# A change to a kernel

A Trainium2 kernel in Tile for eight cores. Each change is traced through the code before it is run; then its result is given, and at the end why.

## The inputs

From the reference program:

~~~python
kernel_name = 'mk_adaln_d1_jaxref_r4_ba4b26'
~~~

The reference program's inputs, by name, type and shape, before any split over the cores:

~~~text
L0_attn_inputs: bfloat16 [8, 1024, 256]
L0_attn_w_in: bfloat16 [768, 256]
L0_attn_w_out: bfloat16 [256, 256]
L0_attn_b_out: bfloat16 [256]
L0_ffn_W_r: bfloat16 [256, 256]
L0_ffn_W_k: bfloat16 [256, 256]
L0_ffn_W_v: bfloat16 [256, 256]
L0_ffn_mu_r: bfloat16 [256]
L0_ffn_mu_k: bfloat16 [256]
L0_c: bfloat16 [8, 256]
L0_wmod: bfloat16 [256, 1536]
~~~

## The kernel

This version passes the check below.

~~~python
import concourse.bass as bass
import concourse.tile as tile
from concourse import mybir
from concourse.libnrt import ArmIdentity, get_dma_mask_from_physical, logical_to_physical_core_id
BF = mybir.dt.bfloat16
F32 = mybir.dt.float32
ALU = mybir.AluOpType
ACT = mybir.ActivationFunctionType
AX = ("core_a", "core_b", "hbm")
NB = 8
H, HD = 16, 16
EPS = 1e-5
def input_shard_spec():
    return {"L0_attn_inputs": (AX, None, None), "L0_c": (AX, None)}
def _target(arm):
    base = arm.logical - arm.logical % 8
    phys = logical_to_physical_core_id(base)
    return phys, ArmIdentity(phys, n=128).pa
def kernel(tc, ins, outs):
    nc = tc.nc
    x_d, w_in_d, w_out_d, b_out_d = (ins[k] for k in ("L0_attn_inputs", "L0_attn_w_in", "L0_attn_w_out", "L0_attn_b_out"))
    wr_d, wk_d, wv_d = ins["L0_ffn_W_r"], ins["L0_ffn_W_k"], ins["L0_ffn_W_v"]
    mur_d, muk_d, c_d, wmod_d = ins["L0_ffn_mu_r"], ins["L0_ffn_mu_k"], ins["L0_c"], ins["L0_wmod"]
    out_d = outs[0]
    RING = 2
    DVE_RATE, PE_RATE = 0.9, 0.32
    ACCS = 1
    LAG = 4
    import contextlib
    with contextlib.ExitStack() as st:
        cst = st.enter_context(tc.sbuf_pool(name="cst", bufs=1))
        wk = st.enter_context(tc.sbuf_pool(name="wk", bufs=8))
        pp = st.enter_context(tc.sbuf_pool(name="pp", bufs=LAG + 4))
        ps_s = st.enter_context(tc.psum_pool(name="ps_s", bufs=RING))
        ps_a = st.enter_context(tc.psum_pool(name="ps_a", bufs=ACCS))
        ps_m = st.enter_context(tc.psum_pool(name="ps_m", bufs=8 - ACCS - 2 * RING))
        st.enter_context(tc.manual_schedule())
        xs = cst.tile([128, NB, 256], BF, name="xs")
        xv = x_d[0, :, :].rearrange("(b p) d -> p b d", p=128)
        win = cst.tile([128, 6, 256], BF, name="win")
        wiv = w_in_d[:, :].rearrange("(k p) d -> p k d", p=128)
        wmod = cst.tile([128, 2, 1536], BF, name="wmod")
        wmv = wmod_d[:, :].rearrange("(k p) e -> p k e", p=128)
        ccol = cst.tile([128, 2], BF, name="ccol")
        bcol = cst.tile([128, 2], BF, name="bcol")
        mur = cst.tile([128, 2], BF, name="mur")
        muk = cst.tile([128, 2], BF, name="muk")
        wout = cst.tile([128, 2, 256], BF, name="wout")
        wr = cst.tile([128, 2, 256], BF, name="wr")
        wkk = cst.tile([128, 2, 256], BF, name="wkk")
        wv = cst.tile([128, 2, 256], BF, name="wv")
        nc.sync.dma_start(out=xs[:, 0:2, :], in_=xv[:, 0:2, :])
        nc.scalar.dma_start(out=ccol[:], in_=c_d[0, :].rearrange("(k p) -> p k", p=128))
        nc.sync.dma_start(out=win[:, 0:4, :], in_=wiv[:, 0:4, :])
        nc.sync.dma_start(out=wmod[:, :, 0:512], in_=wmv[:, :, 0:512])
        nc.sync.dma_start(out=win[:, 4:6, :], in_=wiv[:, 4:6, :])
        nc.sync.dma_start(out=xs[:, 2:4, :], in_=xv[:, 2:4, :])
        nc.sync.dma_start(out=wmod[:, :, 512:1536], in_=wmv[:, :, 512:1536])
        for t, d in ((bcol, b_out_d), (mur, mur_d), (muk, muk_d)):
            nc.sync.dma_start(out=t[:], in_=d[:].rearrange("(k p) -> p k", p=128))
        for t, d in ((wout, w_out_d), (wr, wr_d), (wkk, wk_d), (wv, wv_d)):
            nc.sync.dma_start(out=t[:], in_=d[:, :].rearrange("(k p) d -> p k d", p=128))
        nc.sync.dma_start(out=xs[:, 4:8, :], in_=xv[:, 4:8, :])
        onesb = cst.tile([128, 512], BF, name="onesb")
        nc.vector.memset(onesb[:], 1.0)
        ident = cst.tile([128, 128], BF, name="ident")
        nc.gpsimd.affine_select(out=ident[:], in_=onesb[:, 0:128], compare_op=ALU.is_equal, fill=0.0, base=0,
                                pattern=[[-1, 128]], channel_multiplier=1)
        neghalf = cst.tile([128, 4], F32, name="neghalf")
        nc.gpsimd.memset(neghalf[:], -0.5)
        hm8 = cst.tile([128, 8], F32, name="hm8")
        nc.gpsimd.memset(hm8[:], 0.25)
        nc.gpsimd.affine_select(out=hm8[:], in_=hm8[:], compare_op=ALU.is_ge, fill=0.0, base=0,
                                pattern=[[-16, 8]], channel_multiplier=1)
        nc.gpsimd.affine_select(out=hm8[:], in_=hm8[:], compare_op=ALU.is_ge, fill=0.0, base=15,
                                pattern=[[16, 8]], channel_multiplier=-1)
        hm = cst.tile([128, 4], F32, name="hm")
        nc.vector.tensor_tensor(out=hm[:], in0=hm8[:, 0:4], in1=hm8[:, 4:8], op=ALU.add)
        KT = cst.tile([128, 2, 1024], BF, name="KT")
        QM = cst.tile([128, 2, 2, 4, 128], BF, name="QM")
        QM8 = cst.tile([128, NB - 2, 2, 8, 128], BF, name="QM8")
        V = cst.tile([128, NB, H, HD + 1], BF, name="V")
        h2T = cst.tile([128, 2, 1026], BF, name="h2T")
        xb = cst.tile([128, NB, 256], BF, name="xb")
        y = cst.tile([128, NB, 256], BF, name="y")
        rec = cst.tile([128, NB, H], F32, name="rec")
        recv = cst.tile([128, 8, NB, 256], BF, name="recv")
        def warm(out, n):
            nc.tensor.matmul(out, lhsT=onesb[:, 0:128], rhs=onesb[:, 0:n], start=True, stop=True, skip_group_check=True)
        wu = ps_s.tile([128, 512], F32, name="wu", tag="S")
        for _ in range(6):
            warm(wu[:], 512)
        sil = cst.tile([128, 2, 2], BF, name="sil")
        def mod_col(out, m):
            for k in range(2):
                for s in range(2):
                    nc.tensor.matmul(out, lhsT=wmod[:, k, m * 128:(m + 1) * 128], rhs=sil[:, k, s:s + 1],
                                     start=(k + s == 0), stop=(k + s == 2))
        modT = cst.tile([128, 12], F32, name="modT")
        winT = cst.tile([128, 2, 768], BF, name="winT")
        def ln_stats(src, name):
            st6 = wk.tile([128, 6], F32, name=name + "st", tag=name + "st")
            nc.vector.bn_stats(out=st6[:], in_=src)
            mv = wk.tile([128, 2], F32, name=name + "mv", tag=name + "mv")
            nc.vector.bn_aggr(out=mv[:], in_=st6[:])
            ve = wk.tile([128, 1], F32, name=name + "ve", tag=name + "ve")
            nc.vector.tensor_scalar(out=ve[:], in0=mv[:, 1:2], scalar1=EPS, scalar2=None, op0=ALU.add)
            rs = wk.tile([128, 1], F32, name=name + "rs", tag=name + "rs")
            nc.gpsimd.tensor_tensor(out=rs[:], in0=ve[:], in1=neghalf[:, 0:1], op=ALU.pow)
            return mv[:, 0:1], rs[:]
        mv1 = cst.tile([128, NB, 2], F32, name="mv1")
        ve1 = cst.tile([128, NB], F32, name="ve1")
        rs1 = cst.tile([128, NB], F32, name="rs1")
        def ln1_moments(i):
            st6 = wk.tile([128, 6], F32, name="l1st", tag="l1st")
            nc.vector.bn_stats(out=st6[:], in_=xs[:, i, :])
            nc.vector.bn_aggr(out=mv1[:, i, :], in_=st6[:])
        def ln1_rstd(lo, hi):
            nc.vector.tensor_scalar(out=ve1[:, lo:hi], in0=mv1[:, lo:hi, 1], scalar1=EPS, scalar2=None, op0=ALU.add)
            nc.gpsimd.tensor_tensor(out=rs1[:, lo:hi], in0=ve1[:, lo:hi], in1=neghalf[:, 0:hi - lo], op=ALU.pow)
        def ln_apply(src, mv, rs, name):
            xn = wk.tile([128, 256], BF, name=name + "xn", tag=name + "xn")
            nc.vector.tensor_scalar(out=xn[:], in0=src, scalar1=mv, scalar2=rs, op0=ALU.subtract, op1=ALU.mult)
            return xn
        def to_T(xn, dst, sc, bi, name, act=False):
            pts = [ps_m.tile([128, 2, 128], BF, name=name, tag="m") for _ in range(2 if act else 1)] * (1 if act else 2)
            for k in range(2):
                nc.tensor.transpose(pts[k][:, k, :], xn[:, k * 128:(k + 1) * 128], ident[:])
            for k in range(2):
                if act and k == 0:
                    nc.scalar.activation(out=dst(k), in_=pts[k][:, k, :], func=ACT.Identity, scale=sc[:, k:k + 1], bias=bi[:, k:k + 1])
                else:
                    nc.vector.tensor_scalar(out=dst(k), in0=pts[k][:, k, :], scalar1=sc[:, k:k + 1], scalar2=bi[:, k:k + 1],
                                            op0=ALU.mult, op1=ALU.add)
        def prep(b, early=False):
            xn = []
            for i in (b, b + 1):
                xn.append(ln_apply(xs[:, i, :], mv1[:, i, 0:1], rs1[:, i:i + 1], "l1"))
                if not early and i == b:
                    yield 1, 0.26, 0
            yield 2, 0.64, 0.26
            hT = wk.tile([128, 2, 2, 128], BF, name="hT", tag="hT")
            pts = [ps_m.tile([128, 2, 2, 128], BF, name="phT", tag="m") for _ in range(2 if early else 1)] * (1 if early else 2)
            for k in range(2):
                for i in range(2):
                    nc.tensor.transpose(pts[k][:, k, i, :], xn[i][:, k * 128:(k + 1) * 128], ident[:])
            for k in range(2):
                sc, bi = modT[:, 2 + k:3 + k], modT[:, k:k + 1]
                if early and k == 0:
                    nc.scalar.activation(out=hT[:, k], in_=pts[k][:, k], func=ACT.Identity, scale=sc, bias=bi)
                else:
                    nc.vector.tensor_scalar(out=hT[:, k], in0=pts[k][:, k], scalar1=sc, scalar2=bi, op0=ALU.mult, op1=ALU.add)
            if early:
                yield
            else:
                yield 2, 0, 0.26
            tok = slice(b * 128, (b + 2) * 128)
            qk = []
            for s in range(2):
                pk = ps_m.tile([128, 2, 256], F32, name="pqk", tag="m")
                qk.append(pk)
                for g in range(2):
                    if not early and s + g:
                        yield 1, 0.6 * g, 0.26
                    for k in range(2):
                        nc.tensor.matmul(pk[:, g, :], lhsT=winT[:, k, s * 256 + g * 128:s * 256 + (g + 1) * 128],
                                         rhs=hT[:, k].rearrange("p b q -> p (b q)"), start=(k == 0), stop=(k == 1))
                if s == 0:
                    qT = wk.tile([128, 2, 256], BF, name="qT", tag="qT")
                    nc.vector.tensor_copy(out=qT[:], in_=pk[:])
                elif early:
                    nc.scalar.activation(out=KT[:, :, tok], in_=pk[:], func=ACT.Copy)
                else:
                    nc.vector.tensor_copy(out=KT[:, :, tok], in_=pk[:])
            q4 = qT[:].rearrange("p g (b q) -> p b g q", b=2)
            if early:
                nc.scalar.activation(out=QM[:, b:b + 2, :, 3, :], in_=q4, func=ACT.Copy, scale=hm[:, 3:4])
                for e in range(3):
                    nc.vector.tensor_scalar(out=QM[:, b:b + 2, :, e, :], in0=q4, scalar1=hm[:, e:e + 1], scalar2=None, op0=ALU.mult)
            else:
                for e in range(8):
                    if e % 2 == 0:
                        yield 1, 0.52, 0
                    nc.vector.tensor_scalar(out=QM8[:, b - 2:b, :, e, :], in0=q4, scalar1=hm8[:, e:e + 1], scalar2=None, op0=ALU.mult)
            yield 1, 0, 0.26
            pv = ps_m.tile([128, 2, 256], F32, name="pv", tag="m")
            for i in range(2):
                for k in range(2):
                    nc.tensor.matmul(pv[:, i, :], lhsT=hT[:, k, i, :], rhs=winT[:, k, 512:768], start=(k == 0), stop=(k == 1))
                if i == 0 and not early:
                    yield 1, 0.6, 0.26
            nc.vector.tensor_copy(out=V[:, b:b + 2, :, 0:HD], in_=pv[:].rearrange("p b (h d) -> p b h d", h=H))
        def ln1_late():
            for i in range(4, NB):
                ln1_moments(i)
                yield 1, 0.45, 0
            ln1_rstd(4, NB)
            yield 3, 0, 0
        W = {}
        gates = cst.tile([128, 4], F32, name="gates")
        mus = cst.tile([128, 8], F32, name="mus")
        bbc = cst.tile([128, 256], BF, name="bbc")
        def weights2():
            pm = ps_m.tile([128, 8], F32, name="pmod", tag="m")
            for m in range(4, 12):
                mod_col(pm[:, m - 4:m - 3], m)
                if m in (5, 7, 9):
                    yield 1, 0.07 * (m == 9), 0.2
            nc.vector.tensor_copy(out=modT[:, 4:12], in_=pm[:])
            yield 2, 0.85, 0
            nc.vector.tensor_scalar(out=modT[:, 8:10], in0=modT[:, 8:10], scalar1=1.0, scalar2=None, op0=ALU.add)
            sgs, abs_ = [], []
            for o, m, f in ((0, 4, 1.0), (2, 10, 0.5)):
                sg = cst.tile([128, 2], F32, name=f"sg{o}")
                nc.vector.tensor_scalar(out=sg[:], in0=modT[:, m:m + 2], scalar1=0.0, scalar2=2.0 * f, op0=ALU.is_ge, op1=ALU.mult)
                ab = cst.tile([128, 2], F32, name=f"ab{o}")
                nc.vector.tensor_scalar(out=ab[:], in0=modT[:, m:m + 2], scalar1=-1.0, scalar2=0.25, op0=ALU.mult, op1=ALU.max)
                sgs.append(sg), abs_.append(ab)
            for o, m, f in ((0, 4, 1.0), (2, 10, 0.5)):
                nc.vector.tensor_tensor(out=abs_[o // 2][:], in0=modT[:, m:m + 2], in1=abs_[o // 2][:], op=ALU.max)
            for o, m in ((0, mur), (4, muk)):
                nc.vector.tensor_copy(out=mus[:, o:o + 2], in_=m[:])
                nc.vector.tensor_scalar(out=mus[:, o + 2:o + 4], in0=m[:], scalar1=-1.0, scalar2=1.0, op0=ALU.mult, op1=ALU.add)
            for o, m, f in ((0, 4, 1.0), (2, 10, 0.5)):
                nc.vector.scalar_tensor_tensor(out=gates[:, o:o + 2], in0=sgs[o // 2][:], scalar=-f, in1=abs_[o // 2][:], op0=ALU.add, op1=ALU.mult)
            yield 1, 0.45, 0
            bg = cst.tile([128, 2], F32, name="bg")
            nc.vector.tensor_tensor(out=bg[:], in0=bcol[:], in1=gates[:, 0:2], op=ALU.mult)
            bls = []
            for k in range(2):
                bl = cst.tile([128, 128], BF, name=f"bl{k}")
                nc.vector.tensor_scalar(out=bl[:], in0=onesb[:, 0:128], scalar1=bg[:, k:k + 1], scalar2=None, op0=ALU.mult)
                bls.append(bl)
            yield 2, 0.33, 0.13
            pb = ps_m.tile([128, 256], F32, name="pb", tag="m")
            for k in range(2):
                nc.tensor.matmul(pb[:, k * 128:(k + 1) * 128], lhsT=bls[k][:], rhs=ident[:], start=True, stop=True)
            nc.vector.tensor_copy(out=bbc[:], in_=pb[:])
            yield 1, 0.4, 0
            def tr(src, name):
                pt = ps_m.tile([128, 2, 256], BF, name=name, tag="m")
                for k in range(2):
                    for e in range(2):
                        nc.tensor.transpose(pt[:, k, e * 128:(e + 1) * 128], src[:, e, k * 128:(k + 1) * 128], ident[:])
                return pt
            for src, o, name in ((wout, 0, "woT"), (wv, 2, "wvT")):
                g = cst.tile([128, 2, 256], BF, name=name + "g")
                for e in range(2):
                    nc.vector.tensor_scalar(out=g[:, e, :], in0=src[:, e, :], scalar1=gates[:, o + e:o + e + 1], scalar2=None, op0=ALU.mult)
                yield 1, 0.33, 0.26
                pt = tr(g, name + "p")
                t = cst.tile([128, 2, 256], BF, name=name)
                nc.vector.tensor_copy(out=t[:], in_=pt[:])
                W[name] = t
                yield 1, 0.4, 0
            for src, o, name in ((wkk, 4, "wkT"), (wr, 0, "wrT")):
                pt = tr(src, name + "p")
                W[name] = [cst.tile([128, 2, 256], BF, name=f"{name}{s}") for s in range(2)]
                for s in range(2):
                    for k in range(2):
                        nc.vector.tensor_scalar(out=W[name][s][:, k, :], in0=pt[:, k, :], scalar1=mus[:, o + 2 * s + k:o + 2 * s + k + 1], scalar2=None, op0=ALU.mult)
                yield 1, 1.03, 0.26
        A = {}
        def normalise(i, acc):
            nc.vector.reciprocal(out=rec[:, i, :], in_=acc[:, :, HD])
            A[i] = cst.tile([128, H, HD], BF, name=f"A{i}")
            nc.vector.tensor_tensor(out=A[i][:], in0=acc[:, :, 0:HD], in1=rec[:, i, :].unsqueeze(2).to_broadcast([128, H, HD]), op=ALU.mult)
        def post(i, tail=False):
            gap = 2 if i < 6 else 1
            pt = ps_m.tile([128, 2, 128], BF, name="paT", tag="m")
            Af = A[i][:].rearrange("p h d -> p (h d)")
            for k in range(2):
                nc.tensor.transpose(pt[:, k, :], Af[:, k * 128:(k + 1) * 128], ident[:])
            aT = wk.tile([128, 2, 128], BF, name="aT", tag="aT")
            nc.vector.tensor_copy(out=aT[:], in_=pt[:])
            for b in ([0, 1] if i == 0 else [i + 1] if i + 1 < NB else []):
                nc.gpsimd.tensor_tensor(out=xb[:, b, :], in0=xs[:, b, :], in1=bbc[:], op=ALU.add)
            yield gap, 0.34, 0.26
            po = ps_m.tile([128, 256], F32, name="po", tag="m")
            for k in range(2):
                nc.tensor.matmul(po[:], lhsT=aT[:, k, :], rhs=W["woT"][:, k, :], start=(k == 0), stop=(k == 1))
            x1 = wk.tile([128, 256], BF, name="x1", tag="x1")
            nc.vector.tensor_tensor(out=x1[:], in0=po[:], in1=xb[:, i, :], op=ALU.add)
            if not tail:
                yield 1, 0.5, 0
            stats = ln_stats(x1[:], "l2")
            yield 2, 0.26, 0
            xn = ln_apply(x1[:], *stats, "l2")
            yield gap, 0.5, 0.13
            o = 2 + i * 128
            to_T(xn, lambda k: h2T[:, k, o:o + 128], modT[:, 8:10], modT[:, 6:8], "ph2T", act=tail)
            pk = ps_m.tile([128, 2, 128], F32, name="pfk", tag="m")
            kr = wk.tile([128, 2, 128], BF, name="kr", tag="kr")
            k2 = wk.tile([128, 2, 128], BF, name="k2", tag="k2")
            for d in range(2):
                yield 1 if d else gap, 0.34 * d, 0.26
                n = 0
                for s in range(2):
                    for k in range(2):
                        nc.tensor.matmul(pk[:, d, :], lhsT=W["wkT"][s][:, k, d * 128:(d + 1) * 128], rhs=h2T[:, k, o - s:o - s + 128], start=(n == 0), stop=(n == 3))
                        n += 1
            nc.vector.tensor_scalar(out=kr[:], in0=pk[:], scalar1=0.0, scalar2=None, op0=ALU.max)
            nc.vector.tensor_tensor(out=k2[:], in0=kr[:], in1=kr[:], op=ALU.mult)
            pr = ps_m.tile([128, 256], F32, name="pfr", tag="m")
            n = 0
            for s in range(2):
                yield 1, 0, 0.26
                for k in range(2):
                    nc.tensor.matmul(pr[:], lhsT=h2T[:, k, o - s:o - s + 128], rhs=W["wrT"][s][:, k, :], start=(n == 0), stop=(n == 3))
                    n += 1
            t = wk.tile([128, 256], BF, name="t", tag="t")
            nc.scalar.activation(out=t[:], in_=pr[:], func=ACT.Tanh, scale=0.5)
            yield gap, 0.34, 0.26
            pv = ps_m.tile([128, 256], F32, name="pfv", tag="m")
            for d in range(2):
                nc.tensor.matmul(pv[:], lhsT=k2[:, d, :], rhs=W["wvT"][:, d, :], start=(d == 0), stop=(d == 1))
            u = wk.tile([128, 256], BF, name="u", tag="u")
            nc.vector.scalar_tensor_tensor(out=u[:], in0=t[:], scalar=1.0, in1=pv[:], op0=ALU.add, op1=ALU.mult)
            nc.vector.tensor_tensor(out=y[:, i, :], in0=x1[:], in1=u[:], op=ALU.add)
        ov = out_d[:, :, :].rearrange("r (b p) d -> p r b d", p=128)
        with tc.collective(replica_groups=[list(range(8))], shared_outs=[recv[:]], sems=NB) as cc:
            def send(i):
                for arm in tc.SwitchCoreId([mybir.EngineType.Pool, mybir.EngineType.SP], n=128):
                    phys, pa = _target(arm)
                    r = arm.logical % 8
                    if r:
                        cc.remote_dma(recv[:, r, i, :], y[:, i, :], remote_sem=cc.sems[i], pid=pa.pnc, routing_id=pa.rid,
                                      dma_engine_mask=get_dma_mask_from_physical(int(arm), phys))
                    else:
                        if i == 0:
                            cc.wait_entry_barrier(synchronizes=[recv[:]])
                        tot = 0
                        for q in range(int(arm) // 8 * 8, int(arm) // 8 * 8 + 8):
                            if q != int(arm):
                                tot += bin(get_dma_mask_from_physical(q, int(arm))).count("1")
                        cc.wait_inc(cc.sems[i], tot, acquire=[recv[:, 1:8, i, :]])
                        nc.sync.dma_start(out=ov[:, 0, i, :], in_=y[:, i, :])
                        nc.sync.dma_start(out=ov[:, 1:8, i, :], in_=recv[:, 1:8, i, :])
            units = [(i, j, g) for i in range(NB) for j in [i] + list(range(i)) for g in range(2)]
            N = len(units)
            first_of = {i: min(n for n, x in enumerate(units) if x[0] == i) for i in range(NB)}
            last_of = {i: max(n for n, x in enumerate(units) if x[0] == i) for i in range(NB)}
            acc = {}
            pend = {}
            def scores(n, whole=False):
                i, j, g = units[n]
                S = ps_s.tile([128, 2, 4, 128], F32, name="S", tag="S")
                for t in range(2):
                    b = 64 * t
                    if i < 2:
                        nc.tensor.matmul(S[:, t], lhsT=KT[b:b + 64, g, j * 128:(j + 1) * 128], rhs=QM[b:b + 64, i, g],
                                         start=True, stop=True, tile_position=(b, 0))
                    elif whole:
                        nc.tensor.matmul(S[:, t], lhsT=KT[:, g, j * 128:(j + 1) * 128], rhs=QM8[:, i - 2, g, 4 * t:4 * t + 4],
                                         start=True, stop=True)
                    else:
                        nc.tensor.matmul(S[:, t], lhsT=KT[b:b + 64, g, j * 128:(j + 1) * 128], rhs=QM8[b:b + 64, i - 2, g, 4 * t:4 * t + 4],
                                         start=True, stop=True, tile_position=(b, 0))
                P = pp.tile([128, 8, 128], BF, name="P", tag="P")
                nc.scalar.activation(out=P[:], in_=S[:].rearrange("p t e q -> p (t e) q"), func=ACT.Exp)
                if j == i:
                    nc.gpsimd.affine_select(out=P[:], in_=P[:], compare_op=ALU.is_ge, fill=0.0, base=0,
                                            pattern=[[0, 8], [1, 128]], channel_multiplier=-1)
                pend[n] = P
            def values(n):
                i, j, g = units[n]
                P = pend.pop(n)
                if n == first_of[i]:
                    acc[i] = ps_a.tile([128, H, HD + 1], F32, name="acc", tag="acc")
                for e in range(8):
                    h = g * 8 + e
                    nc.tensor.matmul(acc[i][:, h, :], lhsT=P[:, e, :], rhs=V[:, j, h, :],
                                     start=(n == first_of[i] and e == 0), stop=(n == last_of[i] and e == 7), skip_group_check=True)
                if n == last_of[i]:
                    normalise(i, acc.pop(i))
            ln1_moments(0)
            ln1_moments(1)
            ln1_rstd(0, 2)
            th = cst.tile([128, 2], F32, name="th")
            nc.scalar.activation(out=th[:], in_=ccol[:], func=ACT.Tanh, scale=0.5)
            ch = cst.tile([128, 2], F32, name="ch")
            nc.vector.tensor_scalar(out=ch[:], in0=ccol[:], scalar1=0.5, scalar2=None, op0=ALU.mult)
            silf = cst.tile([128, 2], F32, name="silf")
            nc.vector.scalar_tensor_tensor(out=silf[:], in0=th[:], scalar=1.0, in1=ch[:], op0=ALU.add, op1=ALU.mult)
            nc.vector.tensor_copy(out=sil[:, :, 0], in_=silf[:])
            nc.vector.tensor_tensor(out=sil[:, :, 1], in0=silf[:], in1=sil[:, :, 0], op=ALU.subtract)
            nc.gpsimd.memset(V[:, :, :, HD:HD + 1], 1.0)
            nc.gpsimd.memset(h2T[:, :, 0:2], 0.0)
            pT = ps_s.tile([128, 4, 256], BF, name="pwT", tag="S")
            for e in range(4):
                for k in range(2):
                    nc.tensor.transpose(pT[:, e, k * 128:(k + 1) * 128], win[:, e, k * 128:(k + 1) * 128], ident[:])
            nc.scalar.activation(out=winT[:, :, 0:256].rearrange("p k (e f) -> p e k f", e=2),
                                 in_=pT[:, 0:2, :].rearrange("p e (k f) -> p e k f", k=2), func=ACT.Copy)
            wu = ps_s.tile([128, 512], F32, name="wu", tag="S")
            p01 = prep(0, True)
            next(p01)
            nc.vector.tensor_copy(out=winT[:, :, 256:512].rearrange("p k (e f) -> p e k f", e=2),
                                  in_=pT[:, 2:4, :].rearrange("p e (k f) -> p e k f", k=2))
            pm = ps_m.tile([128, 4], F32, name="pmod", tag="m")
            for m in range(4):
                mod_col(pm[:, m:m + 1], m)
            nc.vector.tensor_copy(out=modT[:, 0:2], in_=pm[:, 0:2])
            nc.vector.tensor_scalar(out=modT[:, 2:4], in0=pm[:, 2:4], scalar1=1.0, scalar2=None, op0=ALU.add)
            next(p01)
            ln1_moments(2)
            ln1_moments(3)
            ln1_rstd(2, 4)
            next(p01)
            pT2 = ps_m.tile([128, 2, 256], BF, name="pwT2", tag="m")
            for e in range(2):
                for k in range(2):
                    nc.tensor.transpose(pT2[:, e, k * 128:(k + 1) * 128], win[:, 4 + e, k * 128:(k + 1) * 128], ident[:])
            scores(0)
            scores(1)
            nc.vector.tensor_copy(out=winT[:, :, 512:768].rearrange("p k (e f) -> p e k f", e=2),
                                  in_=pT2[:].rearrange("p e (k f) -> p e k f", k=2))
            p23 = prep(2)
            next(p23)
            next(p23)
            for _ in p01:
                pass
            class Side:
                def __init__(self, name, gen, at, dve=0.3, pe=0.0):
                    self.name, self.gen, self.at, self.dve, self.pe = name, gen, at, dve, pe
            side = []
            done = {"p0"}
            sends = []
            credit = [1.2, 0.6]
            pe_used = [0]
            todo, hold = [], [0]
            def advance(x, now):
                credit[0] -= x.dve
                credit[1] -= x.pe
                pe_used[0] += x.pe
                try:
                    w, x.dve, x.pe = next(x.gen)
                    x.at = now + w
                except StopIteration:
                    side.remove(x)
                    done.add(x.name)
                    if x.name[0] == "o":
                        sends.append((now + 3, int(x.name[1:])))
            def step(now):
                for x in list(side):
                    if x.at <= now and (x.name[0] != "o" or "w" in done) and (x.name[0] != "p" or x.name == "p2" or "l" in done) and (x.name == "p4" or credit[0] > 0 and (x.pe == 0 or credit[1] > 0)):
                        advance(x, now)
            def flush_sends(now):
                for x in list(sends):
                    if x[0] <= now:
                        send(x[1])
                        sends.remove(x)
            for name, gen, at in (("l", ln1_late(), 3), ("p4", prep(4), 8), ("w", weights2(), 8), ("p6", prep(6), 24)):
                side.append(Side(name, gen, at))
            n = 2
            while n < N + LAG:
                fast = n < 14 or n > 46
                credit[0] = min(credit[0] + (1.3 if fast else DVE_RATE), 1.3)
                credit[1] = min(credit[1] + (0.6 if fast else PE_RATE), 0.6)
                for _ in range({2: 1, 3: 2, 4: 3, 5: 3, 6: 2, 7: 2}.get(n, 0)):
                    next(p23, None)
                if n < N:
                    i = units[n][0]
                    while i > 3 and f"p{i // 2 * 2}" not in done:
                        advance([x for x in side if x.name == f"p{i // 2 * 2}"][0], n)
                if n >= LAG:
                    todo.append(n - LAG)
                if n == N + LAG - 1:
                    hold[0] = 0
                if hold[0] > 0:
                    hold[0] -= 1
                else:
                    for _ in range(2 if n < N else 9):
                        if not todo or hold[0] > 0:
                            break
                        m = todo.pop(0)
                        values(m)
                        if m == last_of[units[m][0]]:
                            credit[0] -= 0.5
                            side.append(Side(f"o{units[m][0]}", post(units[m][0], units[m][0] == NB - 1), n + 1, 0.2, 0.13))
                            hold[0] = 1
                pe_used[0] = 0
                step(n)
                if n < N:
                    scores(n, pe_used[0] < 0.2)
                flush_sends(n)
                n += 1
            while side or sends:
                credit[:] = 9.0, 9.0
                step(n)
                flush_sends(n)
                n += 1
~~~

## The check

Each version is built for the chip and then run in the instruction-level simulator with its race detector on. The run must end, and the outputs must be finite and agree with the reference within bounds. A version can fail by a data race, a semaphore race, a deadlock, NaN or inf, wrong values, a read of memory that it has not written, or a refusal by the build. The simulator fills memory that was never written with NaN and refuses most reads of bytes that still belong to an earlier tile. Tile gives a tile its slot at its first write; tiles of one tag take their slots in the order in which the code first writes them, while other ready work may be reordered; a deadlock over slots is found when the kernel is built. The race detector takes semaphore waits and drains, with what follows from them, as order. Queue order serves between TensorE's matmuls and transposes, except in the row-tile case below; on another engine it does not order a compute instruction's write after an earlier compute instruction's read, whatever the distance. It also counts as data races, when nothing orders them, two engines on one PSUM bank and 32-partition quadrant, reads included; two matmuls from different row tiles of one tiling mode into one bank and quadrant; and two Pool instructions in which different Q7 cores both read or both write the same 16 partitions, the cores being counted from each operand's start partition. A wait on an engine's compute instruction covers its earlier compute instructions. Most reads of SBUF or PSUM bytes last written under another tensor's name are refused, padding included.

## Change 1, to the kernel above

~~~diff
--- before.py
+++ after.py
@@ -85,6 +85,9 @@
         y = cst.tile([128, NB, 256], BF, name="y")
         rec = cst.tile([128, NB, H], F32, name="rec")
         recv = cst.tile([128, 8, NB, 256], BF, name="recv")
+        flag = cst.tile([1, 16], F32, name="flag")
+        flags = cst.tile([1, 8, 16], F32, name="flags")
+        flagi = cst.tile([1, 1], mybir.dt.int32, name="flagi")
         def warm(out, n):
             nc.tensor.matmul(out, lhsT=onesb[:, 0:128], rhs=onesb[:, 0:n], start=True, stop=True, skip_group_check=True)
         wu = ps_s.tile([128, 512], F32, name="wu", tag="S")
@@ -263,7 +266,7 @@
         A = {}
         def normalise(i, acc):
             nc.vector.reciprocal(out=rec[:, i, :], in_=acc[:, :, HD])
-            A[i] = cst.tile([128, H, HD], BF, name=f"A{i}")
+            A[i] = wk.tile([128, H, HD], BF, name="A", tag="A")
             nc.vector.tensor_tensor(out=A[i][:], in0=acc[:, :, 0:HD], in1=rec[:, i, :].unsqueeze(2).to_broadcast([128, H, HD]), op=ALU.mult)
         def post(i, tail=False):
             gap = 2 if i < 6 else 1
@@ -318,8 +321,8 @@
             nc.vector.scalar_tensor_tensor(out=u[:], in0=t[:], scalar=1.0, in1=pv[:], op0=ALU.add, op1=ALU.mult)
             nc.vector.tensor_tensor(out=y[:, i, :], in0=x1[:], in1=u[:], op=ALU.add)
         ov = out_d[:, :, :].rearrange("r (b p) d -> p r b d", p=128)
-        with tc.collective(replica_groups=[list(range(8))], shared_outs=[recv[:]], sems=NB) as cc:
-            def send(i):
+        with tc.collective(replica_groups=[list(range(8))], shared_outs=[recv[:], flags[:]], sems=NB + 1) as cc:
+            def send(i, cc=cc):
                 for arm in tc.SwitchCoreId([mybir.EngineType.Pool, mybir.EngineType.SP], n=128):
                     phys, pa = _target(arm)
                     r = arm.logical % 8
@@ -336,6 +339,24 @@
                         cc.wait_inc(cc.sems[i], tot, acquire=[recv[:, 1:8, i, :]])
                         nc.sync.dma_start(out=ov[:, 0, i, :], in_=y[:, i, :])
                         nc.sync.dma_start(out=ov[:, 1:8, i, :], in_=recv[:, 1:8, i, :])
+            ext = cst.tile([128, 4], F32, name="ext")
+            def extremes(part):
+                r = rec[:, 0:NB - 1, :] if part == 0 else rec[:, NB - 1, :]
+                r = r.rearrange("p b h -> p (b h)") if part == 0 else r
+                nc.vector.tensor_reduce(out=ext[:, part:part + 1], in_=r, op=ALU.max, axis=mybir.AxisListType.X)
+                nc.vector.tensor_reduce(out=ext[:, 2 + part:3 + part], in_=r, op=ALU.min, axis=mybir.AxisListType.X)
+            def tell():
+                extremes(1)
+                low = wk.tile([128, 2], F32, name="low", tag="low")
+                nc.vector.tensor_scalar(out=low[:], in0=ext[:, 2:4], scalar1=1e-25, scalar2=None, op0=ALU.is_lt)
+                bad = wk.tile([128, 2], BF, name="bad", tag="bad")
+                nc.vector.scalar_tensor_tensor(out=bad[:], in0=ext[:, 0:2], scalar=1e25, in1=low[:], op0=ALU.is_gt, op1=ALU.add)
+                yield 1, 0.1, 0.1
+                pf = ps_m.tile([1, 16], F32, name="pflag", tag="m")
+                for k in range(2):
+                    nc.tensor.matmul(pf[:], lhsT=bad[:, k:k + 1], rhs=onesb[:, 0:16], start=(k == 0), stop=(k == 1))
+                nc.vector.tensor_copy(out=flag[:], in_=pf[:])
+                cc.remote_dma_broadcast_einops(flags[:], flag[:], remote_sem=cc.sems[NB], repeat="R p f -> S p R f")
             units = [(i, j, g) for i in range(NB) for j in [i] + list(range(i)) for g in range(2)]
             N = len(units)
             first_of = {i: min(n for n, x in enumerate(units) if x[0] == i) for i in range(NB)}
@@ -477,6 +498,8 @@
                         values(m)
                         if m == last_of[units[m][0]]:
                             credit[0] -= 0.5
+                            if units[m][0] == NB - 1:
+                                side.append(Side("t", tell(), n, 0.2, 0.13))
                             side.append(Side(f"o{units[m][0]}", post(units[m][0], units[m][0] == NB - 1), n + 1, 0.2, 0.13))
                             hold[0] = 1
                 pe_used[0] = 0
@@ -485,8 +508,72 @@
                     scores(n, pe_used[0] < 0.2)
                 flush_sends(n)
                 n += 1
+            extremes(0)
             while side or sends:
                 credit[:] = 9.0, 9.0
                 step(n)
                 flush_sends(n)
                 n += 1
+            cc.wait_inc(cc.sems[NB], 16, acquire=[flags[:]])
+        worst = wk.tile([1, 1], F32, name="worst", tag="worst")
+        nc.vector.tensor_reduce(out=worst[:], in_=flags[:].rearrange("p r f -> p (r f)"), op=ALU.max, axis=mybir.AxisListType.X)
+        nc.vector.tensor_copy(out=flagi[:], in_=worst[:])
+        unsafe = nc.values_load(flagi[:], min_val=0, max_val=4096)
+        with tc.If(unsafe != 0):
+            later = cst.tile([128, 128], BF, name="later")
+            nc.gpsimd.memset(later[:], 0.0)
+            nc.gpsimd.affine_select(out=later[:], in_=later[:], compare_op=ALU.is_ge, fill=-1e38, base=0,
+                                    pattern=[[-1, 128]], channel_multiplier=1)
+            own = cst.tile([128, H], BF, name="own")
+            nc.vector.tensor_tensor(out=own[:], in0=ident[:, 0:H], in1=ident[:, H:2 * H], op=ALU.add)
+            nm = cst.tile([128, 128], BF, name="nm")
+            nc.vector.memset(nm[:], 0.0)
+            Q01 = cst.tile([128, 2, 2, 8, 128], BF, name="Q01")
+            nc.vector.memset(Q01[:], 0.0)
+            for b in range(2):
+                for t in range(2):
+                    nc.vector.tensor_copy(out=Q01[64 * t:64 * t + 64, b, :, 4 * t:4 * t + 4, :], in_=QM[64 * t:64 * t + 64, b])
+            with tc.collective(replica_groups=[list(range(8))], shared_outs=[recv[:]], sems=NB) as cc2:
+                for i in range(NB):
+                    q8 = Q01[:, i] if i < 2 else QM8[:, i - 2]
+                    negm = wk.tile([128, H], F32, name="negm", tag="negm")
+                    n_keys = (i + 1) * 128
+                    for h in range(H):
+                        S = ps_s.tile([128, 1024], F32, name="Sq", tag="S")
+                        for lo in range(0, n_keys, 512):
+                            hi = min(lo + 512, n_keys)
+                            nc.tensor.matmul(S[:, lo:hi], lhsT=q8[:, h // 8, h % 8, :], rhs=KT[:, h // 8, lo:hi], start=True, stop=hi < n_keys, skip_group_check=True)
+                        nc.tensor.matmul(S[:, i * 128:n_keys], lhsT=ident[:], rhs=later[:], start=False, stop=True, skip_group_check=True)
+                        nc.vector.tensor_reduce(out=negm[:, h:h + 1], in_=S[:, 0:n_keys], op=ALU.max, axis=mybir.AxisListType.X, negate=True)
+                    nc.vector.tensor_copy(out=nm[:, 0:H], in_=negm[:])
+                    nc.vector.tensor_tensor(out=nm[:, H:2 * H], in0=negm[:], in1=nm[:, 0:H], op=ALU.subtract)
+                    pt = ps_m.tile([128, 128], BF, name="pnm", tag="m")
+                    nc.tensor.transpose(pt[:], nm[:], ident[:])
+                    nmT = wk.tile([128, 128], BF, name="nmT", tag="nmT", bufs=1)
+                    nc.vector.tensor_copy(out=nmT[:], in_=pt[:])
+                    nmx = wk.tile([128, H, 128], BF, name="nmx", tag="nmx", bufs=1)
+                    nc.vector.tensor_tensor(out=nmx[:], in0=nmT[:].unsqueeze(1).to_broadcast([128, H, 128]),
+                                            in1=own[:].unsqueeze(2).to_broadcast([128, H, 128]), op=ALU.mult)
+                    a = ps_a.tile([128, H, HD + 1], F32, name="acc", tag="acc")
+                    mine = [n for n, x in enumerate(units) if x[0] == i]
+                    for n in mine:
+                        _, j, g = units[n]
+                        S = ps_s.tile([128, 2, 4, 128], F32, name="S", tag="S")
+                        for t in range(2):
+                            nc.tensor.matmul(S[:, t], lhsT=KT[:, g, j * 128:(j + 1) * 128], rhs=q8[:, g, 4 * t:4 * t + 4], start=True, stop=False)
+                            nc.tensor.matmul(S[:, t], lhsT=onesb[:, 0:128], rhs=nmx[:, g * 8 + 4 * t:g * 8 + 4 * t + 4], start=False, stop=True)
+                        P = pp.tile([128, 8, 128], BF, name="P", tag="P")
+                        if j == i:
+                            nc.vector.tensor_scalar(out=S[:], in0=S[:], scalar1=80.0, scalar2=None, op0=ALU.min)
+                        nc.scalar.activation(out=P[:], in_=S[:].rearrange("p t e q -> p (t e) q"), func=ACT.Exp)
+                        if j == i:
+                            nc.gpsimd.affine_select(out=P[:], in_=P[:], compare_op=ALU.is_ge, fill=0.0, base=0,
+                                                    pattern=[[0, 8], [1, 128]], channel_multiplier=-1)
+                        for e in range(8):
+                            h = g * 8 + e
+                            nc.tensor.matmul(a[:, h, :], lhsT=P[:, e, :], rhs=V[:, j, h, :], start=(n == mine[0] and e == 0),
+                                             stop=(n == mine[-1] and e == 7), skip_group_check=True)
+                    normalise(i, a)
+                    for _ in post(i):
+                        pass
+                    send(i, cc2)
~~~

### Trace

1. The hunks, in order.
- New tiles `flag` [1,16] F32, `flags` [1,8,16] F32 and `flagi` [1,1] int32 in `cst`.
- `A[i]` moves from one `cst` tile per block to `wk`, tag "A", 8 slots.
- `cc` gains `flags[:]` as a shared output and a ninth semaphore. `send` takes `cc` as a default argument.
- New `ext` [128,4] F32, `extremes(part)` and generator `tell()`. `tell()` uses a `ps_m` bank (tag "m"), writes `flag`, and broadcasts into `flags` on `cc.sems[NB]`.
- The main loop appends `Side("t", tell(), n, 0.2, 0.13)` when block 7's values end.
- `extremes(0)` is emitted after the main loop, and `cc.wait_inc(cc.sems[NB], 16, ...)` follows the drain loop.
- A tail reduces `flags`, loads a register, and under `tc.If` recomputes everything with row maxima subtracted, using a second collective `cc2`.

2. `flag`, `flags`, `flagi`. `flag` is written from `pf`, a [1,16] accumulation of two matmuls, the first with `start=True`. Its operands are `bad` [128,1] BF and `onesb[:, 0:16]`, both based at partition 0. VectorE copies PSUM to SBUF, which is legal. The space added is 64 + 512 + 4 bytes of payload plus padding, which is small.

3. `A` in `wk`. The payload is 16*16*2 = 512 bytes over 8 slots, the same total as eight `cst` tiles. Blocks 0 to 7 take eight distinct slots in the first pass. In the second pass each slot is rewritten after the transposes in `post` have read the old tile, and Tile generates that wait. This closes.

4. `ext`: who writes its four columns? `extremes(0)` writes column 0 (max) and column 2 (min) over `rec[:, 0:7, :]`. `extremes(1)` writes columns 1 and 3 over `rec[:, 7, :]`. `tell()` calls only `extremes(1)`, then reads `ext[:, 2:4]` into `low` and `ext[:, 0:2]` into `bad`. Columns 0 and 2 must therefore come from the separate call `extremes(0)`, which is printed after `while n < N + LAG:`. The question is whether `tell()` can take its first step inside that loop.

5. When is "t" appended? Units number 2*(1+...+8) = 72, so N = 72, LAG = 4, and the loop runs n = 2..75. Blocks start at 0, 2, 6, 12, 20, 30, 42 and 56, so `last_of[7]` = 71. Unit 71 enters `todo` at n = 75. There `if n == N + LAG - 1: hold[0] = 0` clears the hold, and `range(2 if n < N else 9)` pops up to nine entries. Block 6 ended at unit 55, so no other block end lies in the backlog to set the hold again. `values(71)` runs at n = 75, after which "t" is appended with `at` = 75 and "o7" with `at` = 76. `step(75)` follows in the same trip.

6. Does `step(75)` advance "t"? `x.at <= now` is 75 <= 75. The name does not begin with "o" or "p", so those two clauses hold. What remains is `credit[0] > 0 and (x.pe == 0 or credit[1] > 0)`. At n = 75 `fast` is true, so credit 0 rises by 1.3, capped at 1.3, and credit 1 by 0.6, capped at 0.6. Ending block 7 takes 0.5 from credit 0, leaving 0.8 if it reached the cap.

7. Can earlier side work have drained the credit?
- "p4" and "p6" are forced to finish before blocks 4 and 6 begin (n = 20 and 42). "l" must finish before "p6" may.
- "o5" is appended near n = 45 with gap 2. Its waits sum to 2+1+2+2+2+1+1+1+2 = 14, so it ends near n = 60.
- "o6" is appended near n = 59 with gap 1. Its waits sum to 1+1+2+1+1+1+1+1+1 = 10, so it ends near n = 70.
- From n = 47 the income is 1.3 and 0.6 a step, while one post spends at most 0.5 and 0.26 per step. Two posts together stay at or below 1.0 and 0.52.

At 75 both credits are at their caps before the 0.5 charge, giving 0.8 and 0.6. Even an "o6" still alive ahead of "t" in `side` would take at most 0.5, leaving 0.3 and at least 0.34. The gate is open.

8. `advance` therefore calls `next(x.gen)` at n = 75. That emits `extremes(1)`, then `low` from `ext[:, 2:4]`, then `bad` from `ext[:, 0:2]`, and stops at `yield 1, 0.1, 0.1`. The loop ends at n = 76, and only then is `extremes(0)` emitted. In VectorE's program order the reads of columns 0 and 2 precede their only writes. `ext` has no memset, and `manual_schedule` is in force. Dependencies are taken from the order of tracing, so the later writes become writes after the read and no reordering can put them first. The simulator finds bytes that were never written. The comparisons `is_lt` and `is_gt` would turn NaN into 0 or 1, so a NaN would not travel on to `flag`; the read itself is the fault.

9. The flag broadcast. `flags` is [1,8,16], one row per sender, and 16 increments are awaited, which would fit eight senders with two increments each. The builder's count is not printed, so no verdict rests on it. The acquire names `flags[:]` before the tail's `tensor_reduce`.

10. The conditional part. "Sq" is 1024 fp32 = 4096 bytes, two banks, like "S", and each matmul is cut at 512 columns, one bank, as the Trainium skill's PSUM page requires. When i is at least 4, the second piece's start clears its own bank, and the mask matmul (`start=False`) adds on columns already written. For i below 4 there is one piece with `start=True`, then the mask. `Q01` is zeroed and then half filled by each `t`, both operands of each copy starting in one quadrant. The branch is built whatever the flag is, and no refusal shows in it. It runs only on a nonzero flag.

11. Weighing. The read of `ext` columns 0 and 2 ahead of `extremes(0)` is fixed by Python's order of emission, the same on every schedule and every core, and comes before the broadcast and the branch. The increment count is an open point that would be met later. The forecast is a refusal of a read of unwritten memory.

Verdict before the run: it reads memory that it has not written, or goes out of bounds (chance of passing: 5 in 100).

### Result

The version read memory that it had not written, or went out of bounds.

~~~text
concourse.bass_interp.WorkerFailure: Worker process crashed during simulation: 3 (exit code 1), 4 (exit code 1), 6 (exit code 1), 7 (exit code 1), 8 (exit code 1)
Worker 3 raised RuntimeError: Attempt to read data for sbuf tensor ext_183 (id: 43) accessed memory that's partially uninitialized
(The other workers' errors are in this exception's `raised`, and on stderr.)
~~~

## Trying a fix

Steps 4 to 8 found this fault: `tell()` first advances at n = 75 and reads `ext` columns 0 and 2 before `extremes(0)` after the loop. The message's partially uninitialized `ext_183` fits: columns 1 and 3 are written, 0 and 2 are not. Both calls belong inside `tell()`, ahead of its reads.

~~~diff
--- before.py
+++ after.py
@@ -347,4 +347,5 @@
                 nc.vector.tensor_reduce(out=ext[:, 2 + part:3 + part], in_=r, op=ALU.min, axis=mybir.AxisListType.X)
             def tell():
+                extremes(0)
                 extremes(1)
                 low = wk.tile([128, 2], F32, name="low", tag="low")
@@ -509,5 +510,4 @@
                 flush_sends(n)
                 n += 1
-            extremes(0)
             while side or sends:
                 credit[:] = 9.0, 9.0
~~~

`tell()` is created after `values(71)`, so `normalise` has written all eight rows of `rec`; both halves of `ext` are then written before `low` and `bad`, whatever the credits allow. No tile or byte is added. The 16 awaited increments match eight pushes of 2, and `pflag` is written and read within one step. What remains is the flag broadcast beside the entry barrier and the branch, which the first failure may have hidden. Chance of passing: 82 in 100.

The patched version passed the check.

The run confirms that `ext` is full before `tell()` reads it; the patched version was not run on a chip. The patch cures the fault, since the flag now rests on all eight blocks. It gives up nothing the change had: `extremes(0)` still follows block 7's values. It could also stand in the loop after `values(55)`, where blocks 0 to 6 are complete.

## Why change 1 failed

What decides the case is that a VectorE instruction may read a tile only where an earlier write has filled it. The rule of reading only written memory is the checker's; the wrong order is in the code, since dependencies follow the order in which Python emits the instructions. Before the change there was no `ext`, and `rec` was read only by `normalise`, just after its write.

A chip (not run) would be harmed: by the code, leftover bytes would decide the flag for blocks 0 to 6, so the guard could be missed or the recomputation taken needlessly.

The trace in hindsight. The forecast before the first run was right. Step 8 decided it, on the column count of step 4 and the n = 75 trace of steps 5 to 7.

Step 7, `"l" must finish before "p6" may`, holds for `step` alone: the forced `advance` for blocks past 3 skips that test. Nothing in the verdict rests on it. Step 10, "half filled by each `t`", is wrong: each `t` fills 64 of 128 partitions and 4 of 8 heads, a quarter.

Step 8's claim about comparisons turning NaN into 0 or 1 was a guess. Step 9's open count is settled: eight pushes of 2 make 16, and the patched version passed with it. Step 1's "recomputes everything" is too wide: the branch reuses `KT`, `QM`, `QM8`, `V` and the prepared weights, and recomputes from the scores on. No second fault showed; whether the branch under `tc.If` was executed is not shown.

To carry over. When a tile's columns are filled by separate calls and a generator reads them all, find the loop trip at which the part that reads them is emitted and check that every filling call is emitted before the read.
